# A change to a kernel

A Trainium2 kernel in raw Bass. Each change is traced through the code before it is run; then its result is given, and at the end why.

## The inputs

From the reference program:

~~~python
kernel_name = 'mk_adj_resnorm_d2_adj_r2_12ec9a'
~~~

The reference program's inputs, by name, type and shape:

~~~text
x: float32 [4096, 128]
adj: float32 [4096, 4096]
L0_gnn_gcn_w: float32 [128, 128]
L0_gnn_gcn_b: float32 [128]
L0_gnn_ln_g: float32 [128]
L0_gnn_ln_b: float32 [128]
L0_gnn_w_in: float32 [128, 512]
L0_gnn_conv_w: float32 [256, 4]
L0_gnn_conv_b: float32 [256]
L0_gnn_w_xp: float32 [256, 40]
L0_gnn_w_dt: float32 [8, 256]
L0_gnn_b_dt: float32 [256]
L0_gnn_A_log: float32 [256, 16]
L0_gnn_D_skip: float32 [256]
L0_gnn_w_out: float32 [256, 128]
L1_gnn_x2: float32 [4096, 128]
L1_gnn_eps1: float32 [1]
L1_gnn_eps2: float32 [1]
L1_gnn_W1: float32 [3, 128, 128]
L1_gnn_b1: float32 [3, 128]
L1_gnn_W2: float32 [3, 128, 128]
L1_gnn_b2: float32 [3, 128]
L1_gnn_Wm: float32 [128, 256]
L1_gnn_bm: float32 [128]
~~~

## The kernel

This version passes the check below. Parts that the changes do not touch are left out, as marked.

~~~python
import concourse.bass as bass
from concourse import mybir
from contextlib import ExitStack
F32 = mybir.dt.float32
ALU = mybir.AluOpType
ACT = mybir.ActivationFunctionType
P = 128
N = 4096
D = 128
T = 512
NC = N // T
JT = T // P
G = 2
S = 16
R = 8
KC = 4
HALO = KC - 1
L = 3
NBLK = N // T
RING = 4
SLOTS = 4
SLOTS_C = 3
AHEAD = 2
KEEP = 5
EPS = 1e-5
STAGES = 4
WARM, WARM_W = 3, 256
LOG_EXP = "natural_log_exp_and_others"
ROW_B = 16
ROW_DT = (0, 64)
XP = 64
XP_ROWS = 16 + 2 * S
PACK = {}
_at = 0
for _n, _w in (("gcn_w", D), ("w_in", 4 * P), ("w_xp", G * (R + 2 * S)), ("w_out", G * D),
               ("W1", L * D), ("W2", L * D), ("Wm", 2 * D),
               ("gcn_b", 1), ("ln_g", 1), ("ln_b", 1), ("conv_w", G * KC), ("conv_b", G),
               ("D_skip", G), ("A_log", G * S), ("b1", L), ("b2", L)):
    PACK[_n] = (_at, _at + _w)
    _at += _w
PACK_W = _at
def row(what, n, columns):
    return [(what, n, m) for m in columns]
ALL = range(NBLK)
ONE, X, X2, X1, DOUBLE = ("x", "x2"), ("x",), ("x2",), ("x1",), ("x2", "x1")
def mixed(*lists):
    return [b for q in range(max(len(p) for p in lists)) for p in lists for b in p[q:q + 1]]
RAMP = row(X, 0, ALL)
FILL_BLOCKS = row(X, 1, ALL)
FILL = {"gcn": 0, "cen": 1, "var": 3, "in_x": 7, "x_proj": 3, "dt": 18}
CHUNK_BLOCKS = [
# ... lines 52 to 64 left out
AFTER_BLOCKS = row(X1, 0, (6,)) + row(X1, 1, (6,)) + row(X1, 6, (6,)) + row(X1, 5, (5, 6))
TAIL_BLOCKS = [b for n in range(NC) for b in row(X1, n, (NC - 1,))]
X2_ROWS = (2, 3, 4, 0, 1, 5, 6, 7)
X1_FIRST = (0, 1, 5, 6)
SUMS = [("two", 2, (0, 1)), ("two", 3, (0, 1)),
# ... lines 70 to 76 left out
BANK = [bank for bank, _, _ in SUMS]
LOADS = RAMP + FILL_BLOCKS
FIRST = []
for _blocks in CHUNK_BLOCKS:
    FIRST.append(len(LOADS))
    LOADS = LOADS + _blocks
AFTER_AT = len(LOADS)
LOADS = LOADS + AFTER_BLOCKS
TAIL_AT = len(LOADS)
LOADS = LOADS + TAIL_BLOCKS
assert sorted((part, n, m) for what, n, m in LOADS for part in what) == sorted(
    (part, n, m) for part in ("x", "x1", "x2") for n in range(NC) for m in range(NBLK))
def chunk_blocks(c):
    return CHUNK_BLOCKS[c]
def block_steps(blk):
    return [(part, jt) for part in blk[0] for jt in range(JT)]
def blocks_with(part, n):
    return [i for i, blk in enumerate(LOADS) if part in blk[0] and blk[1] == n]
FIRST_OF = {(part, n): blocks_with(part, n)[0] for part in ("x", "x2") for n in range(NC)}
LAST_OF = {(part, n): blocks_with(part, n)[-1] for part in ("x", "x2") for n in range(NC)}
SUM_OF = {i: next(q for q, (_, n, ms) in enumerate(SUMS) if blk[1] == n and blk[2] in ms)
          for i, blk in enumerate(LOADS) if "x1" in blk[0]}
OPENS = [min(i for i in SUM_OF if SUM_OF[i] == q) for q in range(len(SUMS))]
CLOSES = [max(i for i in SUM_OF if SUM_OF[i] == q) for q in range(len(SUMS))]
assert CLOSES == sorted(CLOSES)
def sum_before(no):
    return max([q for q in range(no) if BANK[q] == BANK[no]], default=-1)
def origin(c):
    return 4
def mlps(c):
    if c == 0:
        return []
    if c < NC - 1:
        return [(c - 1, (24, 26, 28, 30))]
    return [(6, (6, 8, 10, 12)), (7, (24, 26, 28, 30))]
def chain_steps(c):
    table = {}
    def put(unit, half, name, n):
        table.setdefault((unit, half), []).append((name, n))
    put(0, 1, "z", c)
    if c:
        put(2, 0, "out", c - 1)
    for q, halves in mlps(c):
        for l, at in enumerate(halves):
            put(at // 2, at % 2, f"mlp{l}", q)
    if c + 1 < NC:
        at = tuple(2 * origin(c) + q - (c == 0) for q in (-1, 1, 2, 4, 9, 12))
        for name, q in zip(("gcn", "cen", "var", "in_x", "x_proj", "dt"), at):
            put(q // 2, q % 2, name, c + 1)
    return table
COST = {"z": 2, "out": 2, "in_x": 2}
def spread_blocks(c):
    table = chain_steps(c)
    blocks = range(FIRST[c], FIRST[c] + len(chunk_blocks(c)))
# ... lines 131 to 154 left out
BLOCKS = [spread_blocks(c) for c in range(NC)]
def unit_of(i, q):
    return next(((c, u) for c in range(NC) for u in range(S) for h in range(2)
                 for b, lo, hi in BLOCKS[c][u][h] if b == i and lo <= q < hi), None)
UNIT_OF = {i: unit_of(i, len(block_steps(LOADS[i])) - 1) for i in range(FIRST[0], FIRST[-1] + len(chunk_blocks(NC - 1)))}
def rows_complete(n, part):
    i = LAST_OF[part, n]
    return unit_of(i, block_steps(LOADS[i]).index((part, JT - 1)))
def sums_added(c, unit):
    return sum(1 for i in CLOSES if i in UNIT_OF and UNIT_OF[i] < (c, unit))
def sums_here(c, unit):
    before = (c, unit - 1) if unit else (c - 1, S - 1)
    return [no for no, i in enumerate(CLOSES) if UNIT_OF.get(i) == before]
# ... lines 168 to 172 left out
def two_layer_graph_kernel(nc, blocks, x_d, x2_d, pack_d, w_dt_d, eps1_d, eps2_d, bm_d, rows_d, out_d):
    ctx = ExitStack()
    with ctx:
        def sb(name, shape, dt=F32):
            return ctx.enter_context(nc.sbuf_tensor(name, shape, dt))
        def pb(name, shape=(P, T)):
            return ctx.enter_context(nc.psum_tensor(name, list(shape), F32))
        def sem(name):
            return ctx.enter_context(nc.semaphore(name))
        x_s = sb("x_s", [P, N // P, D])
        x2_s = sb("x2_s", [P, N // P, D])
        ring = sb("ring", [P, RING, JT, T])
# ... lines 185 to 205 left out
        mv = sb("mv", [P, 4, JT, 2])
        rstd = sb("rstd", [P, 4, JT])
        nmean = sb("nmean", [P, JT])
        shift = sb("shift", [P, JT])
        pack = sb("pack", [P, PACK_W])
        wx3 = sb("wx3", [P, G, XP])
        w_dt = sb("w_dt", [P, G * P])
        A = sb("A", [P, G, S])
# ... lines 214 to 222 left out
        def w(name):
            return pack[:, PACK[name][0]:PACK[name][1]]
# ... lines 225 to 238 left out
        p_m = pb("p_m")
        p_m4 = p_m[:, :].rearrange("p (t n) -> p t n", t=JT)
        bm_tiles = bm[:, :].rearrange("p (t n) -> p t n", t=1).to_broadcast([P, JT, D])
        def both(row):
            return row.rearrange("p (g t) -> p g t", g=1).to_broadcast([P, G, T])
        s_pack, s_wdt, s_consts_in = sem("s_pack"), sem("s_wdt"), sem("s_consts_in")
        s_xs = [sem(f"s_xs{i}") for i in range(NBLK)]
        s_x2s = [sem(f"s_x2s{i}") for i in range(NBLK)]
        s_zero, s_A, s_idle = sem("s_zero"), sem("s_A"), sem("s_idle")
        s_mean_w, s_cen_w, s_wx3, s_scales, s_one_row = (sem(n) for n in (
            "s_mean_w", "s_cen_w", "s_wx3", "s_scales", "s_one_row"))
        s_gw, s_bxzp, s_wp, s_win, s_bias = (sem(n) for n in ("s_gw", "s_bxzp", "s_wp", "s_win", "s_bias"))
        s_tile = [sem(f"s_tile{i}") for i in range(JT)]
        s_blk = [sem(f"s_blk{i}") for i in range(RING)]
        s_blk_used = sem("s_blk_used")
        s_rows, s_dA = sem("s_rows"), sem("s_dA")
        s_spread = [sem(f"s_spread{i}") for i in range(SLOTS)]
        s_spread_C = [sem(f"s_spread_C{i}") for i in range(SLOTS_C)]
        s_bmul, s_scan, s_cmul = sem("s_bmul"), sem("s_scan"), sem("s_cmul")
        s_state, s_acc = sem("s_state"), sem("s_acc")
        s_px, s_px2, s_ax, s_ax2 = (sem(n) for n in ("s_px", "s_px2", "s_ax", "s_ax2"))
        s_gcn, s_hr, s_cen, s_sq, s_var, s_ln, s_rs, s_h = (sem(n) for n in (
            "s_gcn", "s_hr", "s_cen", "s_sq", "s_var", "s_ln", "s_rs", "s_h"))
        s_xc, s_halo, s_xcopy, s_xcv, s_tap, s_conv, s_u = (sem(n) for n in (
            "s_xc", "s_halo", "s_xcopy", "s_xcv", "s_tap", "s_conv", "s_u"))
        s_z, s_zcopy, s_gate = sem("s_z"), sem("s_zcopy"), sem("s_gate")
        s_dbcp, s_xpart, s_xsum, s_dbc = (sem(n) for n in ("s_dbcp", "s_xpart", "s_xsum", "s_dbc"))
        s_dtp, s_abs, s_sp, s_dt, s_dtu, s_yinit = (sem(n) for n in (
            "s_dtp", "s_abs", "s_sp", "s_dt", "s_dtu", "s_yinit"))
        s_yg, s_o, s_r, s_stats, s_aggr, s_rv, s_shift, s_x1 = (sem(n) for n in (
            "s_yg", "s_o", "s_r", "s_stats", "s_aggr", "s_rv", "s_shift", "s_x1"))
        s_mm2, s_mr2, s_res0, s_res1, s_two_add = (sem(n) for n in ("s_mm2", "s_mr2", "s_res0", "s_res1", "s_two_add"))
        s_l, s_f, s_mg, s_fr, s_fst, s_fv, s_fin, s_fin_dve = (sem(n) for n in (
            "s_l", "s_f", "s_mg", "s_fr", "s_fst", "s_fv", "s_fin", "s_fin_dve"))
        s_out = [sem(f"s_out{i}") for i in range(STAGES)]
        def wait(eng, s, value):
            if value > 0:
                eng.wait_ge(s, value)
        def filled(i):
            return s_blk[i % RING], 16 * (i // RING + (i % RING > 0))
        def sum_bank(no):
            return {"two": p_two, "x": p_x, "x2": p_x2}[BANK[no]]
        def stage(k):
            return dtu[:, k % STAGES // 2, k % 2, :].rearrange("p (t n) -> p t n", t=JT)
        def last_r(k):
            return prod[:, k % 4 // 2, k % 2, :].rearrange("p (t n) -> p t n", t=JT)
        def fcount(k, l):
            done = 0
            for t in range(NC + 5):
                for ll in (2, 1, 0):
                    kk = t - 1 - ll
                    if 0 <= kk < NC:
                        done += 1
                        if (kk, ll) == (k, l):
                            return done
            return 0
        def normalise(eng, k, tiles, part, s_done):
            if k >= STAGES:
                eng.wait_ge(s_out[k % STAGES], 16 * (k // STAGES))
            eng.wait_ge(s_fv, 2 * part + 2)
            for q in tiles:
                last = eng.tensor_scalar(stage(k)[:, q, :], last_r(k)[:, q, :], mv[:, k % 4, q, 0:1],
                                         rstd[:, k % 4, q:q + 1], ALU.subtract, ALU.mult)
            last.then_inc(s_done, 1)
        def end_parts(k):
            if not 0 <= k < NC:
                return []
            if k < NC - 1:
                return [(k, slice(0, JT))]
            return [(k, slice(0, JT // 2)), (k + 1, slice(JT // 2, JT))]
        def layer_bank(l):
            return (p_dA[0][:, :], p_dA[1][:, :], p_h[:, 0, :])[l]
        def merge_bank(part):
            return (p_h[:, 1, :], p_m[:, :])[part % 2].rearrange("p (t n) -> p t n", t=JT)
        block = ctx.enter_context(nc.Block())
        @block.sync
        def _(sp_):
            def load(i):
                _, n, m = LOADS[i]
                wait(sp_, s_blk_used, i - RING + 1)
                sp_.dma_start(ring[:, i % RING, :, :], blocks[n, m]).then_inc(s_blk[i % RING], 16)
            for jt in range(JT):
                sp_.dma_start(ring[:, 0, jt, :], blocks[0, 0, :, jt]).then_inc(s_tile[jt], 16)
            for k in range(1, NBLK):
                load(k)
            for row in ROW_DT:
                sp_.dma_start(w_dt[row:row + R + 1, :], w_dt_d).then_inc(s_wdt, 16)
            sp_.dma_start(scale1[:, :], eps1_d).then_inc(s_consts_in, 16)
            sp_.dma_start(scale2[:, :], eps2_d).then_inc(s_consts_in, 16)
            sp_.dma_start(bm[:, :], bm_d).then_inc(s_consts_in, 16)
            for k in range(NBLK):
                load(NBLK + k)
                sp_.dma_start(x2_s[:, JT * k:JT * (k + 1), :], x2_d[k]).then_inc(s_x2s[k], 16)
            for i in range(2 * NBLK, len(LOADS)):
                load(i)
            for k in range(NC - 1):
                if k < NC - 2:
                    sp_.wait_ge(s_fin, k + 1)
                else:
                    sp_.wait_ge(s_fin_dve, 1)
                sp_.dma_start(out_d[k], stage(k)).then_inc(s_out[k % STAGES], 16)
            k = NC - 1
            for h, s_done, value in ((0, s_fin, NC - 1), (1, s_fin_dve, 2)):
                tiles = slice(h * JT // 2, (h + 1) * JT // 2)
                sp_.wait_ge(s_done, value)
                sp_.dma_start(out_d[k][:, tiles, :], stage(k)[:, tiles, :]).then_inc(s_out[k % STAGES], 16)
            for q in range(STAGES):
                sp_.wait_ge(s_out[q], 16 * (NC // STAGES + (q == k % STAGES)))
        @block.tensor
        def _(pe):
            def first(i, part, jt):
                _, n, m = LOADS[i]
                bank, tiles, s_taken, taken = ((p_x, x_s, s_ax, n) if part == "x" else
                                               (p_x2, x2_s, s_ax2, X2_ROWS.index(n)))
                opens = jt == 0 and i == FIRST_OF[part, n]
                closes = jt == JT - 1 and i == LAST_OF[part, n]
                if opens:
                    wait(pe, s_taken, taken)
                if part == "x2" and jt == 0 and i < FIRST[1]:
                    pe.wait_ge(s_x2s[m], 16)
                return pe.matmul(bank[:, :], tiles[:, JT * m + jt, :], ring[:, i % RING, jt, :],
                                 start=opens, stop=closes)
            def second(i, jt, chunk, unit):
                _, n, m = LOADS[i]
                no = SUM_OF[i]
                opens = jt == 0 and i == OPENS[no]
                closes = jt == JT - 1 and i == CLOSES[no]
                if jt == 0:
                    pe.wait_ge(s_x1, m + 1)
                if opens:
                    pe.wait_ge(s_two_add, 2 + sum_before(no))
                    if BANK[no] == "x":
                        pe.wait_ge(s_ax, NC)
                    elif BANK[no] == "x2":
                        pe.wait_ge(s_ax2, NC)
                    else:
                        pe.wait_ge(s_zcopy, G * (chunk + 1))
                        if unit > origin(chunk) and chunk + 1 < NC:
                            pe.wait_ge(s_dt, G * (chunk + 1) + 1)
                return pe.matmul(sum_bank(no)[:, :], x1[:, m % KEEP, jt, :], ring[:, i % RING, jt, :],
                                 start=opens, stop=closes)
            def block_part(i, lo, hi, chunk=NC - 1, unit=S):
                steps = block_steps(LOADS[i])
                if lo == 0 and i:
                    pe.wait_ge(*filled(i))
                for q in range(lo, hi):
                    part, jt = steps[q]
                    last = second(i, jt, chunk, unit) if part == "x1" else first(i, part, jt)
                    if q == len(steps) - 1:
                        last.then_inc(s_blk_used, 1)
                    elif part == "x" and jt == JT - 1 and i == LAST_OF[part, LOADS[i][1]]:
                        last.then_inc(s_px, 1)
            def adjacency(c, unit, half):
                for i, lo, hi in BLOCKS[c][unit][half]:
                    block_part(i, lo, hi, c, unit)
            def step(name, n):
                if name == "gcn":
                    pe.wait_ge(s_ax, n + 1)
                    if n == 1:
                        pe.wait_ge(s_zcopy, 1)
                    elif n > 1:
                        pe.wait_ge(s_r, n - 1)
                    pe.matmul(p_m[:, :], gcn_w, ax[:, n % 2, :], start=True, stop=True).then_inc(s_gcn, 1)
                elif name == "cen":
# ... lines 403 to 423 left out
                elif name == "x_proj":
                    pe.wait_ge(s_u, G * (n + 1))
                    for g in range(G):
                        last = pe.matmul(p_m[XP * g:XP * (g + 1), :], wx3[:, g, :], u[:, g, :], start=True, stop=True)
                    last.then_inc(s_dbcp, 1)
                elif name == "dt":
                    pe.wait_ge(s_dbc, n + 1)
# ... lines 431 to 434 left out
                elif name == "out":
# ... lines 436 to 440 left out
                    for t in range(JT):
                        for g in range(G):
                            last = pe.matmul(p_m4[:, t, :], y[:, n % 2, g, P * t:P * (t + 1)], w_out[:, g, :],
                                             start=g == 0, stop=g == G - 1)
                    last.then_inc(s_o, 1)
                elif name == "mlp0":
                    pe.wait_ge(s_ax2, n + 1)
                    if n < 6:
                        pe.wait_ge(s_dt, G * (n + 3))
                    elif n == 6:
                        pe.wait_ge(s_r, NC - 1)
                    else:
                        pe.wait_ge(s_res0, n)
                    pe.matmul(p_m[:, :], W2[:, 0, :], ax2[:, n % 2, :], start=True, stop=True).then_inc(s_mm2, 1)
                elif name in ("mlp1", "mlp2"):
                    l = int(name[3])
                    pe.wait_ge(s_mr2, L * n + l)
                    pe.matmul(p_m[:, :], W2[:, l, :], mb[:, (l - 1) % 2, :], start=True, stop=True).then_inc(s_mm2, 1)
                elif name == "mlp3":
                    pe.wait_ge(s_mr2, L * n + L)
                    for t in range(JT):
                        last = pe.matmul(p_m4[:, t, :], mb[:, 0, P * t:P * (t + 1)], Wm[:, 1, :],
                                         start=True, stop=True)
                    last.then_inc(s_mm2, 1)
            pe.wait_ge(s_idle, 1)
            for _ in range(WARM):
                pe.matmul(p_m[:, 0:WARM_W], sq[:, 0:P], sq[:, 0:WARM_W], start=True, stop=True)
            for jt in range(JT):
                pe.wait_ge(s_tile[jt], 32 if jt < 2 else 16)
                block_part(0, jt, jt + 1)
            for k in range(1, NBLK):
                pe.wait_ge(s_xs[k], 16)
                block_part(k, 0, JT)
            pe.wait_ge(s_pack, 16)
            pe.wait_ge(s_wx3, 1)
            pe.wait_ge(s_mean_w, 1)
            pe.wait_ge(s_wdt, 32)
            tile = 0
            for name in ("gcn", "cen", "var", "in_x", "x_proj", "dt"):
                step(name, 0)
                if name == "gcn":
                    for q in range(2 * G):
                        last = pe.matmul(p_h[:, 1, q:q + 1], w_in[:, P * q:P * (q + 1)], w("ln_b"),
                                         start=True, stop=True)
                    last.then_inc(s_bxzp, 1)
                    pe.wait_ge(s_cen_w, 1)
                    pe.wait_ge(s_gw, 1)
# ... lines 488 to 504 left out
            for t in range(NC + 5):
                if t < NC:
                    block_part(TAIL_AT + t, 0, JT)
                if 0 <= t - 4 < NC:
                    k = t - 4
                    pe.wait_ge(s_f, fcount(k, 2))
                    for part, tiles in end_parts(k):
                        wait(pe, s_fr, part - 1)
                        for jt in range(JT)[tiles]:
                            last = pe.matmul(merge_bank(part)[:, jt, :], sq[:, P * jt:P * (jt + 1)], Wm[:, 0, :],
                                             start=True, stop=True)
                        last.then_inc(s_mg, 1)
                for l, src in ((2, ax[:, 1, :]), (1, hr[:, :]), (0, None)):
                    k = t - 1 - l
                    if 0 <= k < NC:
                        if l:
                            pe.wait_ge(s_f, fcount(k, l - 1))
                            moving = src
                        else:
                            pe.wait_ge(s_two_add, SUM_OF[TAIL_AT + k] + 2)
                            wait(pe, s_f, fcount(k - 1, 0))
                            moving = acc2[:, T * k:T * (k + 1)]
                        pe.matmul(layer_bank(l), W1[:, l, :], moving, start=True, stop=True).then_inc(s_l, 1)
        @block.scalar
        def _(act):
            def decay(c, unit):
                i = S * c + unit
                if unit == 0:
                    act.wait_ge(s_dt, G * (c + 1))
                for g in range(G):
                    wait(act, s_scan, G * (i - 1) + g + 1)
                    act.activation(p_dA[g][:, :], dt_[:, c % 2, g, :], ACT.Exp,
                                   scale=A[:, g, unit:unit + 1]).then_inc(s_dA, 1)
            def spread_row(i):
                c, unit = i // S, i % S
                if unit == 0:
                    act.wait_ge(s_rows, 16 * (c + 1))
                wait(act, s_bmul, i - SLOTS + 1)
                act.dma_start(spread[:, i % SLOTS, :],
                              rows_d[c % 2, unit:unit + 1, :].to_broadcast([P, T])).then_inc(s_spread[i % SLOTS], 16)
            def spread_row_C(i):
                c, unit = i // S, i % S
                if unit == 0:
                    act.wait_ge(s_rows, 16 * (c + 1))
                wait(act, s_cmul, i - SLOTS_C + 1)
                act.dma_start(spread_C[:, i % SLOTS_C, :], rows_d[c % 2, S + unit:S + unit + 1, :].to_broadcast([P, T])
                              ).then_inc(s_spread_C[i % SLOTS_C], 16)
            def take_x(n):
                if LOADS[LAST_OF["x", n]][0] == ONE:
                    act.wait_ge(s_px, n - 1)
                else:
                    act.wait_ge(s_blk_used, LAST_OF["x", n] + 1)
                wait(act, s_gcn, n - 1)
                act.activation(ax[:, n % 2, :], p_x[:, :], ACT.Copy).then_inc(s_ax, 1)
            def take_x2(n):
                q = X2_ROWS.index(n)
                act.wait_ge(s_blk_used, LAST_OF["x2", n] + 1)
                wait(act, s_mm2, 4 * (q - 2) + 1)
                act.activation(ax2[:, q % 2, :], p_x2[:, :], ACT.Copy).then_inc(s_ax2, 1)
            def step(name, n):
                b = n % 2
                if name == "gcn":
                    act.wait_ge(s_gcn, n + 1)
                    wait(act, s_z, G * n)
                    act.activation(hr[:, :], p_m[:, :], ACT.Relu, bias=w("gcn_b")).then_inc(s_hr, 1)
                elif name == "cen":
                    act.wait_ge(s_cen, n + 1)
                    wait(act, s_var, n)
                    act.activation(sq[:, :], p_m[:, :], ACT.Square).then_inc(s_sq, 1)
                elif name == "var":
                    act.wait_ge(s_var, n + 1)
                    act.activation(p_m[:, :], p_m[:, :], ACT.Ln, bias=eps_t[:, :]).then_inc(s_ln, 1)
                    act.wait_ge(s_ln, n + 1)
                    act.activation(p_m[:, :], p_m[:, :], ACT.Exp, scale=-0.5).then_inc(s_rs, 1)
                elif name == "in_x":
                    if n == 0:
                        act.wait_ge(s_zero, 1)
                        act.wait_ge(s_bias, 2)
                    else:
                        act.wait_ge(s_conv, G * n)
                        act.activation(xcv[:, :, 0:HALO], xcv[:, :, T:T + HALO], ACT.Copy).then_inc(s_halo, 1)
                        act.wait_ge(s_halo, n)
                    for g, bank in ((0, p_m), (1, p_two)):
                        act.wait_ge(s_xc, G * n + g + 1)
                        act.activation(xcv[:, g, HALO:HALO + T], bank[:, :], ACT.Identity,
                                       bias=b_xz[:, g:g + 1]).then_inc(s_xcopy, 1)
                        act.wait_ge(s_xcopy, G * n + g + 1)
                        act.activation(bank[:, :], bank[:, :], ACT.Identity, bias=b_cv[:, g:g + 1],
                                       scale=conv_w[:, g, HALO:KC]).then_inc(s_xcv, 1)
                elif name == "z":
                    wait(act, s_yg, n)
                    for g, bank in ((0, p_m), (1, p_two)):
                        act.wait_ge(s_z, G * n + g + 1)
                        act.activation(gate[:, g, :], bank[:, :], ACT.Identity,
                                       bias=b_xz[:, G + g:G + g + 1]).then_inc(s_zcopy, 1)
                elif name == "silu":
                    wait(act, s_dtu, n)
# ... lines 602 to 610 left out
                elif name == "x_part":
                    act.wait_ge(s_dbcp, n + 1)
                    act.activation(sq[0:XP_ROWS, :], p_m[XP:XP + XP_ROWS, :], ACT.Copy).then_inc(s_xpart, 1)
                elif name == "rows":
                    act.wait_ge(s_xsum, n + 1)
                    act.dma_start(rows_d[b], dbc[ROW_B:ROW_B + 2 * S, :]).then_inc(s_rows, 16)
                    act.activation(dbc[ROW_DT[1]:ROW_DT[1] + R + 1, :], dbc[0:R + 1, :], ACT.Copy).then_inc(s_dbc, 1)
                elif name == "softplus":
                    for q, (g, bank) in enumerate(((1, p_two), (0, p_m))):
                        act.wait_ge(s_dtp, G * n + q + 1)
                        act.activation(dt_[:, b, g, :], bank[:, :], ACT.Abs).then_inc(s_abs, 1)
                    act.wait_ge(s_abs, 3 * n + 2)
                    act.activation(dt_[:, b, :, :], dt_[:, b, :, :], ACT.Exp, scale=-1.0).then_inc(s_abs, 1)
                    act.wait_ge(s_abs, 3 * n + 3)
                    act.activation(dt_[:, b, :, :], dt_[:, b, :, :], ACT.Ln, bias=1.0).then_inc(s_sp, 1)
                elif name == "y_init":
                    wait(act, s_o, n - 1)
                    for g in range(G):
                        act.activation(y[:, b, g, :], u[:, g, :], ACT.Copy,
                                       scale=D_skip[:, g:g + 1]).then_inc(s_yinit, 1)
                elif name == "x1":
                    act.wait_ge(s_stats, 2 * (n + 1))
                    act.activation(rstd[:, b, :], mv[:, b, :, 1], ACT.Ln, bias=eps_t[:, :]).then_inc(s_rv, 1)
                    act.wait_ge(s_rv, 2 * n + 1)
                    act.activation(rstd[:, b, :], rstd[:, b, :], ACT.Exp, scale=-0.5).then_inc(s_rv, 1)
                    act.wait_ge(s_rv, 2 * n + 2)
                    wait(act, s_x1, n)
                    for t in range(JT):
                        last = act.activation(shift[:, t:t + 1], nmean[:, t:t + 1], ACT.Copy, scale=rstd[:, b, t:t + 1])
                    last.then_inc(s_shift, 1)
                    act.wait_ge(s_shift, n + 1)
                    if n >= KEEP:
                        act.wait_ge(s_blk_used, max(i for i in SUM_OF if LOADS[i][2] == n - KEEP) + 1)
                        act.wait_ge(s_res1, n - KEEP + 1)
                    for t in range(JT):
                        last = act.activation(x1[:, n % KEEP, t, :], r4[:, t, :], ACT.Identity,
                                              bias=shift[:, t:t + 1], scale=rstd[:, b, t:t + 1])
                    last.then_inc(s_x1, 1)
                elif name in ("mlp0", "mlp1", "mlp2"):
                    l = int(name[3])
                    act.wait_ge(s_mm2, 4 * n + l + 1)
                    act.activation(mb[:, l % 2, :], p_m[:, :], ACT.Relu, bias=b2[:, l:l + 1],
                                   scale=scale2[:, :] if l == 0 else 1.0).then_inc(s_mr2, 1)
            def steps_of(c):
                table = {}
                def put(unit, name, n):
                    table.setdefault(unit, []).append((name, n))
# ... lines 658 to 671 left out
                    put(o + 2, "in_x", c + 1)
                    put(o + 3, "silu", c + 1)
                    put(o + 3, "silu_gate", c)
                    put(o + 3, "log_exp", c)
                    put(o + 4, "x_part", c + 1)
                    put(o + 5, "rows", c + 1)
                    put(o + 6, "softplus", c + 1)
                    put(o + 7, "y_init", c + 1)
                return table
            act.dma_start(x_s[:, 0, :], x_d[0, :, 0]).then_inc(s_tile[0], 16)
            act.dma_start(x_s[:, 1:JT, :], x_d[0, :, 1:JT]).then_inc(s_tile[1], 16)
            for k in range(1, NBLK):
                act.dma_start(x_s[:, JT * k:JT * (k + 1), :], x_d[k]).then_inc(s_xs[k], 16)
            act.dma_start(pack[:, :], pack_d).then_inc(s_pack, 16)
            act.preload_act_table_set(LOG_EXP)
            act.wait_ge(s_pack, 16)
            act.activation(A[:, :, :], w("A_log").rearrange("p (g s) -> p g s", g=G), ACT.Exp).then_inc(s_A, 1)
            act.wait_ge(s_A, 1)
            act.activation(A[:, :, :], A[:, :, :], ACT.Copy, scale=-1.0).then_inc(s_A, 1)
            take_x(0)
            for name in ("gcn", "cen", "var", "in_x", "silu", "log_exp", "x_part", "rows", "softplus", "y_init"):
                step(name, 0)
                if name == "gcn":
                    act.wait_ge(s_wp, 1)
                    act.activation(w_in, p_h[:, 0, :], ACT.Copy).then_inc(s_win, 1)
                    act.wait_ge(s_scales, 1)
                if name == "rows":
# ... lines 699 to 728 left out
            for t in range(NC + 5):
                for l, dst in ((2, sq[:, :]), (1, ax[:, 1, :]), (0, hr[:, :])):
                    k = t - 1 - l
                    if 0 <= k < NC:
                        act.wait_ge(s_l, fcount(k, l))
                        if l == 2:
                            wait(act, s_mg, k)
                        act.activation(dst, layer_bank(l), ACT.Relu, bias=b1[:, l:l + 1],
                                       scale=scale1[:, :] if l == 0 else 1.0).then_inc(s_f, 1)
                k = t - 4
                for part, tiles in end_parts(k):
                    b = k % 4
                    act.wait_ge(s_fst, 2 * part + 2)
                    act.activation(rstd[:, b, tiles], mv[:, b, tiles, 1], ACT.Ln, bias=eps_t[:, :]).then_inc(s_fv, 1)
                    act.wait_ge(s_fv, 2 * part + 1)
                    act.activation(rstd[:, b, tiles], rstd[:, b, tiles], ACT.Exp, scale=-0.5).then_inc(s_fv, 1)
        @block.vector
        def _(dve):
            def scans(c, unit):
                i = S * c + unit
                dve.wait_ge(s_bmul, i + 1)
                wait(dve, s_cmul, i)
                wait(dve, s_state, i)
                for g in range(G):
                    dve.wait_ge(s_dA, G * i + g + 1)
                    first = 0.0 if c == 0 else state[:, unit, g:g + 1]
                    dve.tensor_tensor_scan(p_h[:, g, :], p_dA[g][:, :], bh[:, i % 3, g, :], first,
                                           ALU.mult, ALU.add).then_inc(s_scan, 1)
            def times_C(c, unit):
                i = S * c + unit
                wait(dve, s_acc, i - 1)
                dve.wait_ge(s_spread_C[i % SLOTS_C], 16 * (i // SLOTS_C + 1))
                dve.wait_ge(s_scan, G * (i + 1))
                dve.tensor_copy(state[:, unit, :], p_h[:, :, T - 1]).then_inc(s_state, 1)
                dve.tensor_tensor(prod[:, i % 2, :, :], p_h[:, :, :], both(spread_C[:, i % SLOTS_C, :]),
                                  ALU.mult).then_inc(s_cmul, 1)
            def taps(n, g):
                bank = (p_m, p_two)[g]
                dve.wait_ge(s_xcv, G * n + g + 1)
                for k in range(KC - 1):
                    if k:
                        dve.wait_ge(s_tap, (KC - 2) * (G * n + g) + k)
                    dve.scalar_tensor_tensor(out=bank[:, :], in0=xcv[:, g, k:k + T], scalar=conv_w[:, g, k:k + 1],
                                             in1=bank[:, :], op0=ALU.mult, op1=ALU.add
                                             ).then_inc(s_tap if k < KC - 2 else s_conv, 1)
            def add_sum(no):
                n = SUMS[no][1]
                dve.wait_ge(s_blk_used, CLOSES[no] + 1)
                dve.tensor_tensor(acc2[:, T * n:T * (n + 1)], sum_bank(no)[:, :], acc2[:, T * n:T * (n + 1)],
                                  ALU.add).then_inc(s_two_add, 1)
            def statistics(src, s_st, n):
                for t in range(JT):
                    last = dve.bn_stats(bn6[:, t, :], src[:, t, :])
                last.then_inc(s_st, 1)
                dve.wait_ge(s_st, 2 * n + 1)
            def aggregate(s_st, b):
                for t in range(JT):
                    last = dve.bn_aggr(mv[:, b, t, :], bn6[:, t, :])
                return last
            def step(name, n):
                b = n % 2
                if name == "var":
                    dve.wait_ge(s_rs, n + 1)
                    dve.tensor_tensor(hr[:, :], hr[:, :], p_m[:, :], ALU.mult).then_inc(s_h, 1)
                elif name in ("taps0", "taps1"):
                    taps(n, int(name[4]))
                elif name == "x_sum":
                    dve.wait_ge(s_xpart, n + 1)
                    wait(dve, s_dtp, G * n)
                    wait(dve, s_rows, 16 * n)
                    wait(dve, s_x1, n - 1)
                    if n == 0:
                        dve.wait_ge(s_one_row, 1)
                    dve.scalar_tensor_tensor(out=dbc[0:XP_ROWS, :], in0=p_m[0:XP_ROWS, :], scalar=one_row[0:XP_ROWS, :],
                                             in1=sq[0:XP_ROWS, :], op0=ALU.add, op1=ALU.add).then_inc(s_xsum, 1)
                elif name == "dt_sum":
                    dve.wait_ge(s_sp, n + 1)
                    for g, bank in ((1, p_two), (0, p_m)):
                        dve.scalar_tensor_tensor(out=dt_[:, b, g, :], in0=bank[:, :], scalar=0.0, in1=dt_[:, b, g, :],
                                                 op0=ALU.max, op1=ALU.add).then_inc(s_dt, 1)
                elif name == "out":
                    dve.wait_ge(s_o, n + 1)
                    wait(dve, s_dtp, G * min(n + 1, NC))
                    dve.tensor_tensor(r4, p_m4, x_s[:, JT * n:JT * (n + 1), :], ALU.add).then_inc(s_r, 1)
                    dve.wait_ge(s_r, n + 1)
                    statistics(r4, s_stats, n)
                    aggregate(s_stats, b).then_inc(s_aggr, 1)
                    dve.wait_ge(s_aggr, n + 1)
                    dve.tensor_scalar(nmean[:, :], mv[:, b, :, 0], -1.0, None, ALU.mult).then_inc(s_stats, 1)
                elif name == "mlp3":
                    rows = X2_ROWS[n]
                    tiles = resid[:, JT * rows:JT * (rows + 1), :]
                    dve.wait_ge(s_mm2, 4 * n + 4)
                    if rows in X1_FIRST:
                        dve.wait_ge(s_res1, rows + 1)
                        dve.tensor_tensor(tiles, p_m4, tiles, ALU.add).then_inc(s_res0, 1)
                    else:
                        dve.tensor_tensor(tiles, p_m4, bm_tiles, ALU.add).then_inc(s_res0, 1)
            def steps_of(c):
                table = {}
                def put(unit, place, name, n):
                    table.setdefault((unit, place), []).append((name, n))
# ... lines 831 to 844 left out
            dve.memset(eps_t[:, :], EPS)
            dve.wait_ge(s_pack, 16)
            dve.tensor_scalar(u[:, 0, :], w_in, w("ln_g"), None, ALU.mult).then_inc(s_gw, 1)
            dve.wait_ge(s_bxzp, 1)
            dve.tensor_copy(b_xz[:, :], p_h[:, 1, 0:2 * G]).then_inc(s_bias, 1)
            dve.wait_ge(s_bias, 1)
            for g in range(G):
                last = dve.scalar_tensor_tensor(out=b_cv[:, g:g + 1], in0=b_xz[:, g:g + 1],
                                                scalar=conv_w[:, g, HALO:KC], in1=conv_b[:, g:g + 1],
                                                op0=ALU.mult, op1=ALU.add)
            last.then_inc(s_bias, 1)
            dve.wait_ge(s_consts_in, 48)
            dve.tensor_scalar(scale1[:, :], scale1[:, :], 1.0, 1.0, ALU.add, ALU.add)
# ... lines 858 to 877 left out
            dve.wait_ge(s_gate, NC)
            dve.tensor_tensor(y[:, b, :, :], y[:, b, :, :], gate[:, :, :], ALU.mult).then_inc(s_yg, 1)
            for no in sums_here(NC, 0):
                add_sum(no)
# ... lines 882 to 890 left out
            for t in range(NC + 4):
# ... lines 892 to 894 left out
                for part, tiles in end_parts(k):
                    wait(dve, s_fin, k - 3)
                    dve.wait_ge(s_res1, NC if k == NC - 1 else k + 1)
                    dve.wait_ge(s_mg, part + 1)
                    dve.tensor_tensor(last_r(k)[:, tiles, :], merge_bank(part)[:, tiles, :],
                                      resid[:, JT * k:JT * (k + 1), :][:, tiles, :], ALU.add).then_inc(s_fr, 1)
                    dve.wait_ge(s_fr, part + 1)
                    for q in range(JT)[tiles]:
                        last = dve.bn_stats(bn6[:, q, :], last_r(k)[:, q, :])
                    last.then_inc(s_fst, 1)
                    dve.wait_ge(s_fst, 2 * part + 1)
                    for q in range(JT)[tiles]:
                        last = dve.bn_aggr(mv[:, k % 4, q, :], bn6[:, q, :])
                    last.then_inc(s_fst, 1)
            normalise(dve, NC - 2, range(JT), NC - 2, s_fin_dve)
            normalise(dve, NC - 1, range(JT // 2, JT), NC, s_fin_dve)
        @block.gpsimd
        def _(pool):
            def times_B(i):
                c, unit = i // S, i % S
                if unit == 0:
                    pool.wait_ge(s_dtu, c + 1)
                wait(pool, s_scan, G * (i - 2))
                pool.wait_ge(s_spread[i % SLOTS], 16 * (i // SLOTS + 1))
                pool.tensor_tensor(bh[:, i % 3, :, :], both(spread[:, i % SLOTS, :]), dtu[:, c % 2, :, :],
                                   ALU.mult).then_inc(s_bmul, 1)
            def add_product(i):
                c, unit = i // S, i % S
                if unit == 0:
                    pool.wait_ge(s_yinit, G * (c + 1))
                pool.wait_ge(s_cmul, i + 1)
                wait(pool, s_acc, i)
                pool.tensor_tensor(y[:, c % 2, :, :], y[:, c % 2, :, :], prod[:, i % 2, :, :],
                                   ALU.add).then_inc(s_acc, 1)
            def step(name, n):
                b = n % 2
                if name == "dtu":
                    pool.wait_ge(s_dt, G * (n + 1))
                    pool.wait_ge(s_u, G * (n + 1))
                    pool.tensor_tensor(dtu[:, b, :, :], dt_[:, b, :, :], u[:, :, :], ALU.mult).then_inc(s_dtu, 1)
                elif name == "gate_y":
                    pool.wait_ge(s_acc, S * (n + 1))
                    pool.wait_ge(s_gate, n + 1)
                    pool.tensor_tensor(y[:, b, :, :], y[:, b, :, :], gate[:, :, :], ALU.mult).then_inc(s_yg, 1)
                elif name == "resid":
                    pool.wait_ge(s_x1, n + 1)
                    tiles = resid[:, JT * n:JT * (n + 1), :]
                    if n in X1_FIRST:
                        pool.wait_ge(s_consts_in, 48)
                        pool.tensor_tensor(tiles, bm_tiles, x1[:, n % KEEP, :, :], ALU.add).then_inc(s_res1, 1)
                    else:
                        pool.wait_ge(s_res0, X2_ROWS.index(n) + 1)
                        pool.tensor_tensor(tiles, tiles, x1[:, n % KEEP, :, :], ALU.add).then_inc(s_res1, 1)
            pool.memset(xcv[:, :, 0:HALO], 0.0)
# ... lines 949 to 957 left out
            pool.memset(acc2[:, :], 0.0).then_inc(s_two_add, 1)
            pool.wait_ge(s_pack, 16)
            pool.tensor_copy(wx3[:, :, 0:R], w_xp[:, :, 0:R])
            pool.tensor_copy(wx3[:, :, ROW_B:ROW_B + S], w_xp[:, :, R:R + S])
# ... lines 962 to 981 left out
def kernel(**inputs):
# ... lines 983 to 986 left out
    def rows(m):
        m = m.reshape(m.shape[0], -1)
        return m.reshape(-1, P, m.shape[1]).transpose(1, 0, 2).reshape(P, -1)
# ... lines 990 to 997 left out
    x, x2 = (a[n].reshape(NC, JT, P, D).transpose(0, 2, 1, 3) for n in ("x", "x2"))
# ... lines 999 to 1007 left out
    d = {k: nc.dram_tensor(k, v.shape, F32, kind="ExternalInput").ap() for k, v in arrays.items()}
    out = nc.dram_tensor("out_tiles", (NC, P, JT, D), F32, kind="ExternalOutput").ap()
    def spread(ap):
        return ap.rearrange("(a n) -> a n", a=1).to_broadcast([P, ap.shape[0]])
    rows_d = nc.dram_tensor("bc_rows", (2, 2 * S, T), F32, kind="Internal").ap()
# ... lines 1013 to 1018 left out
~~~

## The check

Each version is built for the chip and then run in the instruction-level simulator with its race detector on. The run must end, and the outputs must be finite and agree with the reference within bounds. A version can fail by a data race, a semaphore race, a deadlock, NaN or inf, wrong values, a read of memory that it has not written, or a refusal by the build. The simulator fills memory that was never written with NaN and refuses most reads of bytes that still belong to an earlier tile.

## Change 1, to the kernel above

~~~diff
--- before.py
+++ after.py
@@ -23,8 +23,9 @@
 AHEAD = 2
 KEEP = 5
 EPS = 1e-5
+PIECES = 2
 STAGES = 4
-WARM, WARM_W = 3, 256
+WARM, WARM_W = 2, 256
 LOG_EXP = "natural_log_exp_and_others"
 ROW_B = 16
 ROW_DT = (0, 64)
@@ -94,6 +95,7 @@
     return [i for i, blk in enumerate(LOADS) if part in blk[0] and blk[1] == n]
 FIRST_OF = {(part, n): blocks_with(part, n)[0] for part in ("x", "x2") for n in range(NC)}
 LAST_OF = {(part, n): blocks_with(part, n)[-1] for part in ("x", "x2") for n in range(NC)}
+X2_DOUBLE = [n for n in X2_ROWS if LOADS[LAST_OF["x2", n]][0] == DOUBLE]
 SUM_OF = {i: next(q for q, (_, n, ms) in enumerate(SUMS) if blk[1] == n and blk[2] in ms)
           for i, blk in enumerate(LOADS) if "x1" in blk[0]}
 OPENS = [min(i for i in SUM_OF if SUM_OF[i] == q) for q in range(len(SUMS))]
@@ -108,7 +110,7 @@
         return []
     if c < NC - 1:
         return [(c - 1, (24, 26, 28, 30))]
-    return [(6, (6, 8, 10, 12)), (7, (24, 26, 28, 30))]
+    return [(6, (6, 9, 12, 15)), (7, (24, 26, 28, 30))]
 def chain_steps(c):
     table = {}
     def put(unit, half, name, n):
@@ -248,7 +250,7 @@
         s_mean_w, s_cen_w, s_wx3, s_scales, s_one_row = (sem(n) for n in (
             "s_mean_w", "s_cen_w", "s_wx3", "s_scales", "s_one_row"))
         s_gw, s_bxzp, s_wp, s_win, s_bias = (sem(n) for n in ("s_gw", "s_bxzp", "s_wp", "s_win", "s_bias"))
-        s_tile = [sem(f"s_tile{i}") for i in range(JT)]
+        s_tile = [sem(f"s_tile{i}") for i in range(PIECES * JT)]
         s_blk = [sem(f"s_blk{i}") for i in range(RING)]
         s_blk_used = sem("s_blk_used")
         s_rows, s_dA = sem("s_rows"), sem("s_dA")
@@ -268,14 +270,14 @@
         s_yg, s_o, s_r, s_stats, s_aggr, s_rv, s_shift, s_x1 = (sem(n) for n in (
             "s_yg", "s_o", "s_r", "s_stats", "s_aggr", "s_rv", "s_shift", "s_x1"))
         s_mm2, s_mr2, s_res0, s_res1, s_two_add = (sem(n) for n in ("s_mm2", "s_mr2", "s_res0", "s_res1", "s_two_add"))
-        s_l, s_f, s_mg, s_fr, s_fst, s_fv, s_fin, s_fin_dve = (sem(n) for n in (
-            "s_l", "s_f", "s_mg", "s_fr", "s_fst", "s_fv", "s_fin", "s_fin_dve"))
+        s_l, s_f, s_mg, s_fr, s_fst, s_fv, s_fin, s_fin_dve, s_fin_act = (sem(n) for n in (
+            "s_l", "s_f", "s_mg", "s_fr", "s_fst", "s_fv", "s_fin", "s_fin_dve", "s_fin_act"))
         s_out = [sem(f"s_out{i}") for i in range(STAGES)]
         def wait(eng, s, value):
             if value > 0:
                 eng.wait_ge(s, value)
         def filled(i):
-            return s_blk[i % RING], 16 * (i // RING + (i % RING > 0))
+            return s_blk[i % RING], 16 * (i // RING + (i % RING >= PIECES))
         def sum_bank(no):
             return {"two": p_two, "x": p_x, "x2": p_x2}[BANK[no]]
         def stage(k):
@@ -317,9 +319,10 @@
                 _, n, m = LOADS[i]
                 wait(sp_, s_blk_used, i - RING + 1)
                 sp_.dma_start(ring[:, i % RING, :, :], blocks[n, m]).then_inc(s_blk[i % RING], 16)
-            for jt in range(JT):
-                sp_.dma_start(ring[:, 0, jt, :], blocks[0, 0, :, jt]).then_inc(s_tile[jt], 16)
-            for k in range(1, NBLK):
+            for i in range(PIECES):
+                for jt in range(JT):
+                    sp_.dma_start(ring[:, i, jt, :], blocks[0, i, :, jt]).then_inc(s_tile[JT * i + jt], 16)
+            for k in range(PIECES, NBLK):
                 load(k)
             for row in ROW_DT:
                 sp_.dma_start(w_dt[row:row + R + 1, :], w_dt_d).then_inc(s_wdt, 16)
@@ -335,10 +338,10 @@
                 if k < NC - 2:
                     sp_.wait_ge(s_fin, k + 1)
                 else:
-                    sp_.wait_ge(s_fin_dve, 1)
+                    sp_.wait_ge(s_fin_act, 1)
                 sp_.dma_start(out_d[k], stage(k)).then_inc(s_out[k % STAGES], 16)
             k = NC - 1
-            for h, s_done, value in ((0, s_fin, NC - 1), (1, s_fin_dve, 2)):
+            for h, s_done, value in ((0, s_fin, NC - 1), (1, s_fin_dve, 1)):
                 tiles = slice(h * JT // 2, (h + 1) * JT // 2)
                 sp_.wait_ge(s_done, value)
                 sp_.dma_start(out_d[k][:, tiles, :], stage(k)[:, tiles, :]).then_inc(s_out[k % STAGES], 16)
@@ -379,15 +382,15 @@
                                  start=opens, stop=closes)
             def block_part(i, lo, hi, chunk=NC - 1, unit=S):
                 steps = block_steps(LOADS[i])
-                if lo == 0 and i:
+                if lo == 0 and i >= PIECES:
                     pe.wait_ge(*filled(i))
                 for q in range(lo, hi):
                     part, jt = steps[q]
                     last = second(i, jt, chunk, unit) if part == "x1" else first(i, part, jt)
                     if q == len(steps) - 1:
                         last.then_inc(s_blk_used, 1)
-                    elif part == "x" and jt == JT - 1 and i == LAST_OF[part, LOADS[i][1]]:
-                        last.then_inc(s_px, 1)
+                    elif part in ("x", "x2") and jt == JT - 1 and i == LAST_OF[part, LOADS[i][1]]:
+                        last.then_inc(s_px if part == "x" else s_px2, 1)
             def adjacency(c, unit, half):
                 for i, lo, hi in BLOCKS[c][unit][half]:
                     block_part(i, lo, hi, c, unit)
@@ -465,12 +468,15 @@
             pe.wait_ge(s_idle, 1)
             for _ in range(WARM):
                 pe.matmul(p_m[:, 0:WARM_W], sq[:, 0:P], sq[:, 0:WARM_W], start=True, stop=True)
-            for jt in range(JT):
-                pe.wait_ge(s_tile[jt], 32 if jt < 2 else 16)
-                block_part(0, jt, jt + 1)
-            for k in range(1, NBLK):
-                pe.wait_ge(s_xs[k], 16)
-                block_part(k, 0, JT)
+            for k in range(NBLK):
+                if k:
+                    pe.wait_ge(s_xs[k], 16)
+                if k < PIECES:
+                    for jt in range(JT):
+                        pe.wait_ge(s_tile[JT * k + jt], 32 if k == 0 and jt < 2 else 16)
+                        block_part(k, jt, jt + 1)
+                else:
+                    block_part(k, 0, JT)
             pe.wait_ge(s_pack, 16)
             pe.wait_ge(s_wx3, 1)
             pe.wait_ge(s_mean_w, 1)
@@ -558,7 +564,10 @@
                 act.activation(ax[:, n % 2, :], p_x[:, :], ACT.Copy).then_inc(s_ax, 1)
             def take_x2(n):
                 q = X2_ROWS.index(n)
-                act.wait_ge(s_blk_used, LAST_OF["x2", n] + 1)
+                if LOADS[LAST_OF["x2", n]][0][-1] == "x2":
+                    act.wait_ge(s_blk_used, LAST_OF["x2", n] + 1)
+                else:
+                    act.wait_ge(s_px2, 1 + X2_DOUBLE.index(n))
                 wait(act, s_mm2, 4 * (q - 2) + 1)
                 act.activation(ax2[:, q % 2, :], p_x2[:, :], ACT.Copy).then_inc(s_ax2, 1)
             def step(name, n):
@@ -681,8 +690,13 @@
             act.dma_start(x_s[:, 0, :], x_d[0, :, 0]).then_inc(s_tile[0], 16)
             act.dma_start(x_s[:, 1:JT, :], x_d[0, :, 1:JT]).then_inc(s_tile[1], 16)
             for k in range(1, NBLK):
+                if k < 4:
+                    act.wait_ge(s_tile[(0, 0, 3, 7)[k]], 16)
+                else:
+                    act.wait_ge(*filled(k - 2))
                 act.dma_start(x_s[:, JT * k:JT * (k + 1), :], x_d[k]).then_inc(s_xs[k], 16)
-            act.dma_start(pack[:, :], pack_d).then_inc(s_pack, 16)
+                if k == 6:
+                    act.dma_start(pack[:, :], pack_d).then_inc(s_pack, 16)
             act.preload_act_table_set(LOG_EXP)
             act.wait_ge(s_pack, 16)
             act.activation(A[:, :, :], w("A_log").rearrange("p (g s) -> p g s", g=G), ACT.Exp).then_inc(s_A, 1)
@@ -742,6 +756,18 @@
                     act.activation(rstd[:, b, tiles], mv[:, b, tiles, 1], ACT.Ln, bias=eps_t[:, :]).then_inc(s_fv, 1)
                     act.wait_ge(s_fv, 2 * part + 1)
                     act.activation(rstd[:, b, tiles], rstd[:, b, tiles], ACT.Exp, scale=-0.5).then_inc(s_fv, 1)
+            k = NC - 2
+            act.wait_ge(s_fv, 2 * k + 2)
+            act.wait_ge(s_stats, 2 * NC + 1)
+            for t in range(JT):
+                last = act.activation(shift[:, t:t + 1], nmean[:, t:t + 1], ACT.Copy, scale=rstd[:, k % 4, t:t + 1])
+            last.then_inc(s_shift, 1)
+            act.wait_ge(s_shift, NC + 1)
+            act.wait_ge(s_out[k % STAGES], 16 * (k // STAGES))
+            for t in range(JT):
+                last = act.activation(stage(k)[:, t, :], last_r(k)[:, t, :], ACT.Identity,
+                                      bias=shift[:, t:t + 1], scale=rstd[:, k % 4, t:t + 1])
+            last.then_inc(s_fin_act, 1)
         @block.vector
         def _(dve):
             def scans(c, unit):
@@ -906,7 +932,9 @@
                     for q in range(JT)[tiles]:
                         last = dve.bn_aggr(mv[:, k % 4, q, :], bn6[:, q, :])
                     last.then_inc(s_fst, 1)
-            normalise(dve, NC - 2, range(JT), NC - 2, s_fin_dve)
+                    if k == NC - 2:
+                        dve.wait_ge(s_fst, 2 * part + 2)
+                        dve.tensor_scalar(nmean[:, :], mv[:, k % 4, :, 0], -1.0, None, ALU.mult).then_inc(s_stats, 1)
             normalise(dve, NC - 1, range(JT // 2, JT), NC, s_fin_dve)
         @block.gpsimd
         def _(pool):
~~~

### Trace

1. The hunks in order.
- Constants: `PIECES = 2`, and `WARM` goes from 3 to 2 matmuls into `p_m`.
- `X2_DOUBLE`: rows whose last x2 block is a DOUBLE, in `X2_ROWS` order.
- `mlps(7)`: the row-6 half units become 6, 9, 12, 15 (`p_m`, `mb`).
- Semaphores: `s_tile` grows to 8 and `s_fin_act` is new. `filled` tests `>= PIECES`.
- SP: ring slots 0 and 1 are loaded in tile pieces, whole loads start at 2, and the end waits use `s_fin_act` 1 and `s_fin_dve` 1.
- PE: `block_part` skips `filled` for i < 2, increments `s_px2`, and has a new opening loop.
- ACT: `take_x2` may wait on `s_px2`. The x loads are throttled by `s_tile` and `s_blk`, and the pack load moves after k = 6. A final normalise of row 6 is added (`shift`, `nmean`, `rstd`, `stage(6)`).
- DVE: `normalise(NC-2)` is removed, and `nmean` is written for k = 6 with an `s_stats` increment.

2. Ring counts. `s_blk[0]` gets its first increment from load(4), and `s_blk[1]` from load(5). `filled(4)` is `s_blk[0], 16*(1+0)` = 16 and `filled(5)` is 16. `filled(2)` is `s_blk[2], 16*(0+1)` = 16 and `filled(6)` is 32. Each agrees with the number of whole loads into that slot. The slot is not overwritten early: load(4) waits `s_blk_used` 1, load(5) waits 2, and the loads of 2 and 3 have a wait of 0 or less on fresh slots. Successive increments of one `s_blk` are separated by PE's use of the slot. This closes.

3. PE opening. For k = 0 the waits are `s_tile[0]` 32, `s_tile[1]` 32, `s_tile[2]` 16 and `s_tile[3]` 16. For k = 1 they are `s_xs[1]` 16, then `s_tile[4..7]` 16 each. For k = 2 they are `s_xs[2]`, then `filled(2)`. `s_tile[0]` has two writers: SP's `ring[:, 0, 0, :]` piece (16) and ACT's `x_s[:, 0, :]` load (16). `s_tile[1]` has two as well. The full 32 covers both DMAs, so PE's waits are sound.

4. ACT's throttle. The first trip, k = 1, is `act.wait_ge(s_tile[(0, 0, 3, 7)[k]], 16)`, which is `s_tile[0] >= 16`. k = 2 takes `s_tile[3]` and k = 3 takes `s_tile[7]`, each with SP's piece as its single writer. k = 4 to 7 take `filled(2..5)`, all at 16.

5. Question: which increment meets `s_tile[0] >= 16` at k = 1? The increments are SP's `sp_.dma_start(ring[:, i, jt, :], ...).then_inc(s_tile[JT * i + jt], 16)` with i = jt = 0, and ACT's own `act.dma_start(x_s[:, 0, :], ...).then_inc(s_tile[0], 16)`. Nothing waits between them. They are issued by two sequencers, and neither issuing engine waits for the other's transfer. The Trainium skill's DMA page says that nothing orders DMAs across the engines, and that when two DMAs in flight share a semaphore an intermediate count does not tell whose bytes have landed. So 16 can be met by SP's piece, by ACT's load, or by shares of both. The semaphore's final total is 32, and this wait sits halfway.

6. Could anything make that harmless to the check? No data access rests on the wait: the guarded DMA writes `x_s[:, 4:8, :]`, which is fresh, and PE waits 32 and `s_xs[1]` separately. The values are therefore right either way. The fault is in the semaphore itself: a wait that either of two unordered increments can meet. Before the change `s_tile[0]` was waited on only at its total of 32. No printed line orders one DMA before the other. The finding stands as a semaphore race, on every schedule, since the unordered pair is in the program's first DMAs.

7. Deadlock of the throttle: load(4) needs `s_blk_used` 1, which needs block 0, whose x tiles are issued before any wait. load(5) needs block 1 and `s_xs[1]`, issued at k = 1 once `s_tile[0]` reaches 16. ACT at k = 6 needs load(4), at k = 7 load(5); both depend only on earlier x loads. Pack is issued at k = 6, and its consumers wait `s_pack`. There is no cycle.

8. `s_px2`. For a DOUBLE block the steps are x2 jt 0 to 3, then x1, so q = 3 is not the last step and `s_px2` rises there. For ONE or X2 the x2 part ends the block and `s_blk_used` serves. The `[-1] == "x2"` test separates the same cases. `1 + X2_DOUBLE.index(n)` needs rows to close in `X2_ROWS` order; CHUNK_BLOCKS is partly left out, so this is not settled here. Reading `p_x2` while x1 steps of that block run is guarded: a sum in that bank opens behind `pe.wait_ge(s_ax2, NC)`, and a next x2 group behind `wait(pe, s_taken, taken)`.

9. `mlps(7)`: mlp0 to mlp3 for row 6 fall at units 3, 4.5, 6 and 7.5. mlp1 and mlp2 wait `s_mr2`, mlp3 waits `s_mr2` 21, and mlp0 of row 7 waits `s_res0` 7. ACT's and DVE's placements lie in left-out `steps_of` lines, so nothing is concluded about them.

10. ACT's tail. `s_stats` stands at 2*8 = 16 after the eight `out` steps, and DVE's k = 6 increment makes 17 = `2 * NC + 1`. `s_fst` is 2*6+2 = 14 before `nmean` is read from `mv[:, 2]`. ACT's older `nmean` and `shift` reads end before `s_x1` 8, which PE's TAIL blocks (m = 7) wait for, and DVE reaches part 6 through `s_mg`, which follows those. `s_fv` 14 covers row 6's `rstd`. `s_shift` was 8, so `NC + 1` is 9, and the new `shift` is complete before it serves as bias.

11. Stage 6 uses slot 2, whose previous output is row 2: `s_out[2]` 16*(6//4) = 16. SP waits `s_fin_act` 1 before sending it. The second half of row 7 is now the only `s_fin_dve` increment, and SP waits 1. `nmean * rstd` negated as bias with scale `rstd` gives `(x-mean)*rstd`, the same value as `normalise`. ACT operands are SBUF `[P,1]` columns, which are legal. This closes.

12. Weighing: the ring counts, tail and throttle progress hold on the printed lines. The order of `s_px2` and the mlp spacing rest partly on unseen lines. One fault is met first and on every schedule: ACT's wait for 16 on `s_tile[0]`, which two unordered DMAs each raise by 16. The forecast is a semaphore race reported at ACT's k = 1 wait, with values otherwise expected to be right.

Verdict before the run: it fails with a semaphore race (chance of passing: 14 in 100).

### Result

The version failed with a semaphore race.

~~~text
SemaphoreRace: Activation (I-1938) waits for semaphore $132 s_tile0 >= 16, which can be met by SP (I-52) (incremented it to 16) and also by Activation (I-1935) (incremented it to 32): on hardware the wait may pass after either.
~~~

## Trying a fix

Step 5 found this: waiter I-1938 is the k = 1 throttle, SP's I-52 the first ring piece, Activation's I-1935 the `x_s[:, 0, :]` load. The throttle needs a semaphore with one writer; `s_tile[2]`, raised only by SP, supplies it. No other printed throttle wait repeats the slip.

~~~diff
--- before.py
+++ after.py
@@ -692,5 +692,5 @@
             for k in range(1, NBLK):
                 if k < 4:
-                    act.wait_ge(s_tile[(0, 0, 3, 7)[k]], 16)
+                    act.wait_ge(s_tile[(0, 2, 3, 7)[k]], 16)
                 else:
                     act.wait_ge(*filled(k - 2))
~~~

`s_tile[2]` ends at 16 and only SP's third piece raises it, so the wait has one source. That piece waits for nothing, hence no deadlock. The later throttles on `s_blk` are safe, since each next load into the slot follows PE's use of the counted one. The remaining risk is a fault hidden so far, in the `s_px2` order or the mlp spacing, which rest partly on left-out lines. Chance of passing: 85 in 100.

The patched version passed the check.

The run confirms that the one moved wait clears the message and that the rest of the change passes with it; it was not run on a chip. The patch cures the fault: `s_tile[2]` has SP's third piece as its only writer. It gives up one detail of the pacing, since ACT's k = 1 load now follows SP's third piece, where the old wait could pass after SP's first piece or after ACT's own load. The try says that the throttle needs a semaphore with one writer; that is stricter than the rule, since a wait for the full 32 on `s_tile[0]` would also leave no increment uncounted.

## Why change 1 failed

An increment that a wait did not count is safe when it is ordered after the wait or after the increments counted; here neither DMA is so ordered. The Trainium skill's DMA page adds that two DMAs in flight on one semaphore can fill a count between them. Before the change the only printed waiter, PE, asked for the full total.

On a chip the wait could pass after either, but it guards only the start of a load into a fresh region, while PE waits for the total and for `s_xs[1]`. The printed code therefore shows a shift in timing and no wrong data: only the checker objects (chip not run).

The trace in hindsight. The forecast was right. Step 5 decided it, and step 6 rightly found that no data rests on the wait.

One ground of step 10 bears checking: ACT's older reads "end before `s_x1` 8, which PE's TAIL blocks (m = 7) wait for". TAIL_BLOCKS are `row(X1, n, (NC - 1,))`, so m = 7 and the wait is `s_x1` 8: recounted, it holds.

Step 11 words the bias wrongly where it says `nmean * rstd` negated: `nmean` already holds minus the mean, and `shift` takes the product as it is. Its conclusion, `(x-mean)*rstd`, is right.

The patched version keeps `s_px2`, the 6, 9, 12, 15 spacing and the ACT tail as the change wrote them. Its run passed with them together, so the doubts in steps 8 and 9 brought no failure in this check; none of these hunks was tested alone.

To carry over. When a change adds a wait for a count on a semaphore, list every increment of it and check that each one the wait does not count is ordered after the wait or after the increments it counts, even if the wait only paces later loads.
